# A change to a kernel

A Trainium2 kernel in raw Bass. Each change is traced through the code before it is run; then its result is given, and at the end why.

## The inputs

From the reference program:

~~~python
kernel_name = 'mk_macaron_d1_jaxref_r4_edfe48'
_drawn_inputs = setup_inputs
def setup_inputs(seed: int=0):
    np.random.seed(seed)
    _w = jnp.asarray
    def _L0_attn_setup():
        import jax, jax.numpy as jnp
        import numpy as np
        B, T, D = (2, 512, 256)
        H = 16
        HD = D // H
        WINDOW = 128
        N_GLOBAL = 1
        SCALE = 1.0 / np.sqrt(HD)
        def _attend_mask(T):
            idx = jnp.arange(T)
            dist = jnp.abs(idx[:, None] - idx[None, :])
            attend = dist <= WINDOW
            glb = idx < N_GLOBAL
            attend = attend | glb[:, None] | glb[None, :]
            return attend
        key = jax.random.key(seed)
        ks = jax.random.split(key, 5)
        scale_w = 1.0 / np.sqrt(D)
        return {'x': jax.random.normal(ks[0], (B, T, D), dtype=jnp.float32), 'Wq': jax.random.normal(ks[1], (D, D), dtype=jnp.float32) * scale_w, 'Wk': jax.random.normal(ks[2], (D, D), dtype=jnp.float32) * scale_w, 'Wv': jax.random.normal(ks[3], (D, D), dtype=jnp.float32) * scale_w, 'Wo': jax.random.normal(ks[4], (D, D), dtype=jnp.float32) * scale_w}
    _L0_attn_in = _L0_attn_setup()
    def _L0_ffn_setup():
        import jax, jax.numpy as jnp
        import numpy as np
        CAPACITY_FACTOR = 1.25
        key = jax.random.key(seed)
        ks = jax.random.split(key, 6)
        B, S, H, E = (4, 1024, 256, 8)
        scale = 1.0 / np.sqrt(H)
        return {'tokens': jax.random.normal(ks[0], (B, S, H), dtype=jnp.float32), 'gate_w': jax.random.normal(ks[1], (E, H), dtype=jnp.float32) * scale, 'w1': jax.random.normal(ks[2], (E, H, H), dtype=jnp.float32) * scale, 'b1': jax.random.normal(ks[3], (E, H), dtype=jnp.float32) * 0.01, 'w2': jax.random.normal(ks[4], (E, H, H), dtype=jnp.float32) * scale, 'b2': jax.random.normal(ks[5], (E, H), dtype=jnp.float32) * 0.01}
    _L0_ffn_in = _L0_ffn_setup()
    _d = {'L0_attn_x': _L0_attn_in['x'], 'L0_attn_Wq': _L0_attn_in['Wq'], 'L0_attn_Wk': _L0_attn_in['Wk'], 'L0_attn_Wv': _L0_attn_in['Wv'], 'L0_attn_Wo': _L0_attn_in['Wo'], 'L0_ffn_gate_w': _L0_ffn_in['gate_w'], 'L0_ffn_w1': _L0_ffn_in['w1'], 'L0_ffn_b1': _L0_ffn_in['b1'], 'L0_ffn_w2': _L0_ffn_in['w2'], 'L0_ffn_b2': _L0_ffn_in['b2']}
    _x0 = _d['L0_attn_x']
    _d['L0_attn_x'] = jax.random.normal(jax.random.fold_in(jax.random.key(seed), 1), (4, 2048, 256), dtype=_x0.dtype)
    del _x0
    return _d
def setup_inputs(seed=0):
    import zlib
    import numpy as np
    out = dict(_drawn_inputs(seed))
    spreads = {}
    factors = {}
    for name, (base, spread) in spreads.items():
        noise = np.random.default_rng([zlib.crc32(name.encode()), seed]).standard_normal(out[name].shape)
        drawn = base * np.exp(spread * noise) if base else spread * noise
        out[name] = jnp.asarray(drawn.astype(out[name].dtype))
    for name, factor in factors.items():
        out[name] = (out[name] * factor).astype(out[name].dtype)
    return out
~~~

## The kernel

This version passes the check below. Parts that the changes do not touch are left out, as marked.

~~~python
import concourse.bass as bass
from concourse import mybir
from contextlib import ExitStack
FP32 = mybir.dt.float32
BF16 = mybir.dt.bfloat16
I32 = mybir.dt.int32
ALU = mybir.AluOpType
ACT = mybir.ActivationFunctionType
AX = mybir.AxisListType
B, T, D = 4, 2048, 256
H, HD = 16, 16
E = 8
# ... lines 13 to 17 left out
P = 128
NT = T // P
KC = D // P
HG = 4
NG = H // HG
SP = 32
VW = HD + 1
WIN = 2 * WINDOW + SP
# ... lines 26 to 29 left out
C_IDENT = 0
# ... lines 31 to 36 left out
def build(nc, x, wqk, wback, wv, wo, gate, w1, b1, w2, b2, consts, x1, out):
    ctx = ExitStack()
    with ctx:
        def sb(name, shape, dt=FP32):
            return ctx.enter_context(nc.sbuf_tensor(name, shape, dt))
# ... lines 42 to 48 stand in the diff
        xn = sb("xn", [P, 4, D])
        wo_turned = sb("wo_turned", [P, KC, D])
        gate_fold = sb("gate_fold", [P, KC, E])
        gate_sum = sb("gate_sum", [P, E])
# ... lines 53 to 63 left out
        wv_sb = sb("wv_sb", [P, KC, D])
        wo_sb = sb("wo_sb", [P, KC, D])
        gate_sb = sb("gate_sb", [P, KC, E])
        con = sb("con", [P, C_END])
# ... lines 68 to 74 stand in the diff
        s0T = sb("s0T", [P, NT, H])
        row_max = sb("row_max", [P, 2, HG, NT])
        p0_arg = sb("p0_arg", [P, NT, HG])
        p0 = sb("p0", [P, 2, NT, HG])
# ... lines 79 to 105 left out
        ident = con[:, C_IDENT:C_IDENT + P]
        band = [con[:, C_BAND + i * WIN:C_BAND + (i + 1) * WIN] for i in range(3)]
        pick = con[:, C_PICK:C_PICK + NG * SP].rearrange("p (g c) -> p g c", g=NG)
        diag = con[:, C_DIAG:C_DIAG + H * VW]
        rank = con[:, C_RANK:C_RANK + E]
        v_heads = v_sb[:, :, 0:H * VW].rearrange("p t (h c) -> p t h c", c=VW)
# ... lines 112 to 118 stand in the diff
                 "peak_ready", "peak0_ready", "sg_ready", "pg_ready", "pg_pads",
# ... lines 120 to 126 stand in the diff
        sems = {n: ctx.enter_context(nc.semaphore(n)) for n in names}
        nums = [s.num for s in sems.values()]
        assert max(nums) - min(nums) + 1 == len(nums)
        S = sems
# ... lines 131 to 228 left out
        def experts(src, dst, flags):
# ... lines 230 to 239 left out
            with nc.Fori(0, N // 512) as c:
                norm_tokens(load=lambda sp: sp.dma_start(x_ring[0][:, :, :], chunk_of(src, c))
                            .then_inc(S["x_ring0"], 16))
                with nc.Fori(0, E) as e:
                    kept = nc.values_load(flags[0:1, bass.ds(e, 1)], min_val=0, max_val=1)
                    with nc.If(kept != 0):
                        with nc.Block() as block:
                            @block.sync
                            def _(sp):
                                for to, frm in ((w1_sb, w1[bass.ds(e, 1)].rearrange("o p k n -> p (o k) n")),
# ... lines 250 to 252 left out
                                    sp.dma_start(to, frm).then_inc(S["setup_in"], 16)
# ... lines 254 to 281 left out
                            def _(dve):
                                dve.wait_ge(S["pool_step"], 1)
                                for t in range(4):
                                    dve.wait_ge(S["pe_step"], KC + t + 1)
                                    dve.scalar_tensor_tensor(out=x_ring[0][:, t, :], in0=banks[2 + t][:, 0:D],
                                                             scalar=weight[:, t:t + 1], in1=x_ring[0][:, t, :],
                                                             op0=ALU.mult, op1=ALU.add)
                        reset()
                with nc.Block() as block:
                    @block.sync
                    def _(sp):
                        sp.dma_start(chunk_of(dst, c), x_ring[0][:, :, :]).then_inc(S["stored"], 16)
# ... lines 294 to 310 stand in the diff
            opens, begins, ends = {}, {}, {}
            def opening(step, quarter, *event):
                opens.setdefault(4 * step + quarter, []).append(event)
            def begin(step, quarter, *event):
                begins.setdefault(4 * step + quarter, []).append(event)
            def end(step, quarter, *event):
                ends.setdefault(4 * step + quarter, []).append(event)
            def norm(i, step):
                for t in range(4):
                    opening(step + 3, t, "NORM", i, t)
                for p in range(2):
                    begin(step + 4, 3, "XT", i, p)
                    opening(step + 5, 0, "XT_IN", i, p)
                begin(step + 7, 2, "GATE", i)
                opening(step + 7, 3, "GATE_IN", i)
            order = []
# ... lines 327 to 333 stand in the diff
                if phase == "EARLY":
                    end(step - 4 if b else -24, 0, "LOAD", i)
                else:
                    late = step - 4
                    end(late - 1, 0, "LOAD", i)
                    for p in range(2):
                        begin(late, 1, "TURN_ATTN", i, p)
# ... lines 341 to 353 left out
            for n in range(NG * nb):
                for c in range(4):
# ... lines 356 to 360 left out
                    opening(t, done, "PIECE1", n, c)
                    end(t, done, "REST", n, c)
                    opening(t, done + 2, "PIECE2", n, c)
                    end(t, done + 2, "PIECE3", n, c)
                    end(t + 5, 3, "STACK", n, c)
                end(NT * n + NT - 1, 3, "KEY0", n)
                begin(NT * n + NT, 0, "TURN_MAX", n)
# ... lines 368 to 375 stand in the diff
                    for part in range(4):
                        if u < 7:
                            begin(r + 10 + 2 * u, part, "VALUES", b, u, part)
                        else:
                            begin(r + 23, 1 + part // 2, "VALUES", b, u, part)
                    if u < 7:
                        opening(r + 11 + 2 * u, 0, "VALUES_IN", b, u)
# ... lines 383 to 385 left out
                for stage, t in enumerate((-5, -1, 3, 7, 11, 15, 23, 27, 31) if b else (1, 3, 5, 7, 9, 11, 23, 27, 31)):
                    for part in range(FIRST_PARTS[stage]):
                        begin(r + t, 3 + part // 2, "FIRST", b, stage, part)
                    late = (FIRST_PARTS[stage] + 1) // 2
# ... lines 390 to 392 left out
            if first:
# ... lines 394 to 396 left out
                for half in range(2):
                    begin(2 + 4 * half, 3, "FOLD", half)
                    opening(3 + 4 * half, 0, "FOLD_IN", half)
                last = max(max(opens), max(ends)) // 4 + 1
                for part, at in enumerate((NT * NG * nb + 1, last)):
                    for op in range(ROUTE_OPS[part]):
                        end(at, 4 * op + 3 if part == 0 else op, "ROUTE", part, op)
                end(last, ROUTE_OPS[1], "COUNT")
            return order, opens, begins, ends
# ... lines 406 to 415 stand in the diff
            steps = range(min(ends) // 4, max(max(opens), max(ends)) // 4 + 1)
            events = []
            for k in steps:
                pv, b = k - LAG_PV, k - LAG_B
                for h in range(HG):
# ... lines 421 to 437 stand in the diff
            for now, event in enumerate(events):
                kind = event[0]
                if kind in FILLS:
                    key = event[:-1] if kind in PARTED else event
                    if key not in place:
                        free = [i for i in range(2) if emptied[i] is not None]
# ... lines 444 to 453 left out
        def attend(nb, dram, batch_at, tiles_at, first):
            order, events, place = schedule(nb, first)
# ... lines 456 to 465 left out
            def bank_of(*key):
                return misc[place[key][0]]
            def filled(*key):
                m, n = place[key]
                return S[f"misc_full{m}"], n + 1
            def emptied(*key):
                m, n = place[key]
                return S[f"misc_free{m}"], n + 1
            def claim(pe, *key):
                m, n = place[key]
                if n:
                    pe.wait_ge(S[f"misc_free{m}"], n)
            def full_sem(*key):
                return S[f"misc_full{place[key][0]}"]
            def free_sem(*key):
                return S[f"misc_free{place[key][0]}"]
# ... lines 482 to 501 left out
            def route_view(part):
                first_tile, end_tile = ROUTE_TILES[part]
# ... lines 504 to 513 left out
            with nc.Block() as block:
                @block.sync
                def _(sp):
# ... lines 517 to 530 left out
                    for kind, *n in events:
# ... lines 532 to 553 left out
                        elif kind == "STACK":
# ... lines 555 to 560 left out
                            for piece, ready in enumerate(("piece1_ready", "piece2_ready", "piece3_ready")):
                                sp.wait_ge(S[ready], i + 1)
                                for t in range(TERMS):
                                    at = slice(HD * t, HD * (t + 1))
# ... lines 565 to 586 left out
                def _(pe):
# ... lines 588 to 591 left out
                    for kind, *n in events:
# ... lines 593 to 600 left out
                            last.then_inc(full_sem("XT", i, p), 1)
                        elif kind == "GATE":
# ... lines 603 to 611 left out
                            for t in range(4):
                                for k in range(KC):
                                    for s in range(4):
                                        at = P * t + SP * s
# ... lines 616 to 621 left out
                            last.then_inc(full_sem("GATE", i), 1)
# ... lines 623 to 642 left out
                            last.then_inc(full_sem("FOLD", half), 1)
# ... lines 644 to 655 left out
                            last.then_inc(full_sem("TURN_ATTN", i, p), 1)
# ... lines 657 to 670 left out
                                last.then_inc(full_sem("PROJECT", i, p), 1)
                        elif kind == "QK":
                            g, c, part = n
                            half, k = divmod(part, KC)
                            if part == 0:
                                if g == 0 and c == 0 and first:
                                    pe.wait_ge(S["wqk_ready"], 1)
                                pe.wait_ge(*emptied("XT", early_index[g // NG, c], 1))
                                claim(pe, "QK", g, c)
                            for s in range(4):
                                at = 512 * c + 256 * half
# ... lines 682 to 685 left out
                            if part == 3:
                                last.then_inc(full_sem("QK", g, c), 1)
                        elif kind == "VALUES":
                            b, u, part = n
                            t, k = divmod(part, KC)
                            if part == 0:
                                pe.wait_ge(*emptied("XT", early_index[b, u // 2], 1))
                                claim(pe, "VALUES", b, u)
                            for s in range(4):
                                at = (2 * u + t) * P + SP * s
# ... lines 696 to 698 left out
                            if part == 3:
                                last.then_inc(full_sem("VALUES", b, u), 1)
                        elif kind == "FIRST":
                            b, stage, part = n
                            m = bank_of("FIRST", b, stage)
                            if stage == 0:
                                pe.wait_ge(*emptied("XT", early_index[b, 0], 1))
                                claim(pe, "FIRST", b, stage)
                                for g in range(NG):
                                    for k in range(KC):
                                        for s in range(4):
                                            at = slice(SP * s, SP * (s + 1))
                                            last = pe.matmul(m[at, g:g + 1], wqk_sb[:, g, k, at], xnT[:, k, 0:1],
                                                             start=(k == 0), stop=(k == KC - 1))
                            elif stage == 1:
                                pe.wait_ge(*emptied("FIRST", b, 0))
                                pe.wait_ge(S["wback_in"], 32 * (b + 1))
                                claim(pe, "FIRST", b, stage)
                                for k in range(KC):
                                    for g in range(NG):
                                        for s in range(4):
                                            at = k * P + SP * s
# ... lines 721 to 723 left out
                            elif stage == 2:
                                half, k = divmod(part, KC)
                                if part == 0:
                                    pe.wait_ge(*emptied("FIRST", b, 1))
                                    pe.wait_ge(*emptied("XT", early_index[b, 3], 1))
                                    claim(pe, "FIRST", b, stage)
                                for g in range(4):
                                    at = 512 * g + 256 * half
# ... lines 732 to 734 left out
                            elif stage == 3:
                                pe.wait_ge(*emptied("FIRST", b, 2))
# ... lines 737 to 740 left out
                            elif stage == 4:
                                pe.wait_ge(S["peak_ready"], b + 1)
                                claim(pe, "FIRST", b, stage)
                                last = pe.transpose(m[0:1, 0:P], small[:, 0:1], ident)
                            elif stage == 5:
                                pe.wait_ge(*emptied("FIRST", b, 4))
                                claim(pe, "FIRST", b, stage)
                                last = pe.matmul(m[:, 0:H], ones[0:1, :], small[0:1, 32:32 + H],
# ... lines 749 to 755 stand in the diff
                            elif stage == 7:
                                if part == 0:
                                    pe.wait_ge(S["pg_ready"], b + 1)
                                    pe.wait_ge(S["pg_pads"], b + 1)
                                    pe.wait_ge(*emptied("VALUES", b, NT // 2 - 1))
                                    claim(pe, "FIRST", b, stage)
# ... lines 762 to 765 left out
                            elif stage == 8:
                                pe.wait_ge(*emptied("FIRST", b, 7))
# ... lines 768 to 770 left out
                            if part == FIRST_PARTS[stage] - 1:
                                last.then_inc(full_sem("FIRST", b, stage), 1)
# ... lines 773 to 788 left out
                        elif kind == "TURN_MAX":
# ... lines 790 to 792 left out
                            pe.transpose(bank_of("TURN_MAX", g)[0:NT * HG, 0:P],
                                         row_max[:, g % 2, :, :].rearrange("p h t -> p (h t)"), ident)\
                              .then_inc(full_sem("TURN_MAX", g), 1)
                        elif kind == "B":
# ... lines 797 to 804 left out
                            if i >= len(b_ring):
                                pe.wait_ge(S["exp_ready"], i - len(b_ring) + 1)
                            for s in range(4):
                                start, final = max(c0, SP * s), min(c1, SP * s + WIN)
                                last = pe.matmul(
                                    b_ring[i % len(b_ring)][SP * s:SP * (s + 1), start:final],
                                    k_stack[g % 2][0:SROWS, h, WINDOW + P * j + SP * s:WINDOW + P * j + SP * (s + 1)],
                                    q_stack[g % 2][0:SROWS, h, P * (j - 1) + start:P * (j - 1) + final],
# ... lines 813 to 834 stand in the diff
                            pe.wait_ge(S["route_step"], sum(ROUTE_OPS))
                            for i, (array, more) in enumerate(((0, False), (1, True), (2, False))):
                                to = b_ring[0][0:1, 0:E] if array == 0 else b_ring[0][0:1, E:2 * E]
# ... lines 838 to 851 stand in the diff
                        act.wait_ge(S["pads_ready"], 1)
                    for kind, *n in events:
                        if kind == "NORM":
                            i, t = n
                            if t == 0:
                                act.wait_ge(S["shift_ready"], i + 1)
                                if early_count[i]:
                                    act.wait_ge(*filled("XT", early[early_count[i] - 1], 1))
# ... lines 860 to 862 left out
                        elif kind == "FOLD_IN":
                            half, = n
                            act.wait_ge(*filled("FOLD", half))
                            if half == 0:
                                act.activation(wo_turned[:, :, :],
                                               bank_of("FOLD", 0)[:, :].rearrange("p (k n) -> p k n", k=KC), ACT.Copy)\
                                   .then_inc(free_sem("FOLD", 0), 1)
                            else:
                                act.activation(gate_sum[:, :], bank_of("FOLD", 1)[:, E * KC:E * (KC + 1)], ACT.Copy)\
                                   .then_inc(S["fold_ready"], 1)
                                act.activation(gate_fold[:, :, :], bank_of("FOLD", 1)[:, 0:E * KC]
                                               .rearrange("p (k e) -> p k e", k=KC), ACT.Copy)\
                                   .then_inc(free_sem("FOLD", 1), 1)
                        elif kind == "XT_IN":
                            i, p = n
                            act.wait_ge(*filled("XT", i, p))
                            act.activation(turned(i)[:, :, 2 * P * p:2 * P * (p + 1)],
                                           bank_of("XT", i, p)[:, :].rearrange("p (k n) -> p k n", k=KC),
                                           ACT.Copy).then_inc(free_sem("XT", i, p), 1)
                        elif kind == "TURN_ATTN_IN":
                            i, p = n
                            _, _, b, c = order[i]
                            if c == 0 and p == 0:
                                act.wait_ge(S["peak_ready"], min(b + 2, nb))
                            act.wait_ge(*filled("TURN_ATTN", i, p))
                            act.activation(attnT[:, p, :, :],
                                           bank_of("TURN_ATTN", i, p)[:, :].rearrange("p (k n) -> p k n", k=KC),
                                           ACT.Copy).then_inc(free_sem("TURN_ATTN", i, p), 1)
                        elif kind == "PIECE1":
# ... lines 892 to 895 left out
                            act.wait_ge(*filled("QK", g, c))
                            act.activation(pieces[i % 2][:, 0, :], bank_of("QK", g, c)[:, :], ACT.Copy)\
                               .then_inc(S["piece1_ready"], 1)
                        elif kind == "PIECE2":
                            g, c = n
                            i = 4 * g + c
                            act.wait_ge(*emptied("QK", g, c))
                            act.activation(pieces[i % 2][:, 1, :], rest[:, :], ACT.Copy)\
                               .then_inc(S["piece2_ready"], 1)
                        elif kind == "VALUES_IN":
                            b, u = n
                            act.wait_ge(*filled("VALUES", b, u))
                            act.activation(v_heads[:, 2 * u:2 * u + 2, :, 0:HD],
                                           bank_of("VALUES", b, u)[:, :].rearrange("p (t h c) -> p t h c", t=2, c=HD),
                                           ACT.Copy).then_inc(free_sem("VALUES", b, u), 1)
                        elif kind == "FIRST_OUT":
                            b, stage = n
                            act.wait_ge(*filled("FIRST", b, 2))
                            act.activation(strip_rows, bank_of("FIRST", b, 2)[:, :], ACT.Copy)\
                               .then_inc(free_sem("FIRST", b, 2), 1)
                        elif kind == "FIRST_IN" and n[1] == 5:
                            b, stage = n
                            act.wait_ge(*emptied("FIRST", b, 5))
                            act.activation(pgT[:, :, 0:H], sg_arg, ACT.Exp, scale=LOGIT_SCALE)\
                               .then_inc(S["pg_ready"], 1)
                        elif kind == "EXP0":
                            g, = n
                            act.wait_ge(S["p0_arg_ready"], g + 1)
                            if g >= 2:
                                act.wait_ge(S["glob_ready"], 4 * (g - 1))
                            act.activation(p0[:, g % 2, :, :], p0_arg[:, :, :], ACT.Exp,
                                           scale=LOGIT_SCALE).then_inc(S["p0_ready"], 1)
                        elif kind == "B":
# ... lines 929 to 936 stand in the diff
                                           ACT.Exp, scale=LOGIT_SCALE).then_inc(S["exp_ready"], 1)
                        elif kind == "K_ONES":
                            h, = n
                            act.activation(k_stack[1][KROWS:SROWS, h, :].rearrange("p (a b) -> p a b", b=P),
                                           ones[KROWS:SROWS, :].unsqueeze(1)
                                           .to_broadcast([SROWS - KROWS, (T + 2 * WINDOW) // P, P]),
                                           ACT.Copy).then_inc(S["k_ones1"], 1)
                        elif kind == "ROUTE" and n[1] == 1:
                            part, _ = n
# ... lines 946 to 964 stand in the diff
                            _, phase, b, c = order[i]
                            tiles = slice(4 * c, 4 * c + 4)
                            pool.wait_ge(S["moments_ready"], 4 * i + 4)
                            if i:
# ... lines 969 to 986 left out
                            else:
                                late = i - early_count[i]
                                pool.tensor_tensor(mean_move[:, :], mean_var[:, i % 2, :, 0], neg_mean[:, b % 2, tiles],
                                                   ALU.add).then_inc(S["move_ready"], 1)
# ... lines 991 to 995 left out
                                pool.wait_ge(S["moved"], 2 * late + 1)
                                pool.wait_ge(*emptied("GATE", i))
                                pool.tensor_tensor(late_move[:, :, :], late_raw[:, late_at(i), :, :], late_move[:, :, :],
                                                   ALU.subtract).then_inc(S["moved"], 1)
                                pool.wait_ge(S["moved"], 2 * late + 2)
# ... lines 1001 to 1004 left out
                        elif kind == "BASE":
                            i, = n
                            _, _, b, c = order[i]
                            pool.wait_ge(*emptied("GATE", early_index[b, c]))
                            pool.wait_ge(S["shift_ready"], early_index[b, c] + 1)
                            late = i - early_count[i]
                            if late == 0 and first:
                                pool.wait_ge(S["fold_ready"], 1)
                            if late >= 2:
                                pool.wait_ge(*emptied("GATE", late_index[divmod(late - 2, 4)]))
# ... lines 1015 to 1023 left out
                        elif kind == "FIRST" and n[1] == 2 and n[2] == 0:
                            b, stage, part = n
                            pool.wait_ge(*filled("FIRST", b, 1))
                            pool.memset(pgT[:, :, H:SP], 0.0).then_inc(S["pg_pads"], 1)
                        elif kind == "CUT":
                            n, = n
                            g, j = divmod(n, NT)
                            pool.wait_ge(S["exp_ready"], HG * (n + 1))
                            if j > 0:
                                part = probs[:, j % 4, :, 0:P]
                                pool.affine_select(out=part, in_=part, compare_op=ALU.is_ge, fill=0.0,
                                                   base=0, pattern=[[0, HG], [1, P]],
                                                   channel_multiplier=-1).then_inc(S["band_ready"], 1)
                            if j < NT - 1:
                                part = probs[:, j % 4, :, 2 * P:3 * P]
                                pool.affine_select(out=part, in_=part, compare_op=ALU.is_ge, fill=0.0,
                                                   base=0, pattern=[[0, HG], [-1, P]],
                                                   channel_multiplier=1).then_inc(S["band_ready"], 1)
                        elif kind == "GLOB":
# ... lines 1043 to 1049 left out
                            at = VW * HG * (g % NG)
# ... lines 1051 to 1057 left out
                def _(dve):
# ... lines 1059 to 1067 left out
                    for kind, *n in events:
# ... lines 1069 to 1082 left out
                        elif kind == "ROUTE":
# ... lines 1084 to 1118 left out
                            else:
                                at = slice(0, 64) if part == 0 and op == 17 else slice(64, 112) if part == 0 else slice(0, 16)
# ... lines 1121 to 1138 left out
                        elif kind == "GATE_IN":
# ... lines 1140 to 1145 left out
                                   .then_inc(free_sem("GATE", i), 1)
                            else:
                                late = i - early_count[i]
# ... lines 1149 to 1153 left out
                                   .then_inc(free_sem("GATE", i), 1)
# ... lines 1155 to 1161 left out
                               .then_inc(free_sem("PROJECT", i, p), 1)
# ... lines 1163 to 1168 left out
                            dve.tensor_tensor(rest[:, :], bank_of("QK", g, c)[:, :], pieces[i % 2][:, 0, :],
                                              ALU.subtract).then_inc(free_sem("QK", g, c), 1)
                        elif kind == "FIRST_IN":
                            b, stage = n
                            m = bank_of("FIRST", b, stage)
                            done = free_sem("FIRST", b, stage)
# ... lines 1175 to 1184 left out
                            elif stage == 2:
                                dve.wait_ge(*emptied("FIRST", b, 2))
                                dve.tensor_reduce(small[:, 0:1], strip_rows, AX.X, ALU.max)\
                                   .then_inc(S["peak_ready"], 1)
                            elif stage == 3:
                                turned_rows = m[:, :].rearrange("p (c g e) -> p g c e", c=4, g=4)
                                dve.tensor_copy(s0T[:, :, :].rearrange("p (g c) h -> p g c h", g=4),
                                                turned_rows[:, :, :, H:2 * H]).then_inc(S["s0_ready"], 1)
# ... lines 1193 to 1198 left out
                            elif stage == 5:
                                dve.wait_ge(*emptied("FIRST", b, 3))
                                dve.tensor_tensor(sg_arg, sg_arg, m[:, 0:H].unsqueeze(1).to_broadcast([P, NT, H]),
                                                  ALU.subtract).then_inc(done, 1)
                            elif stage == 6:
                                if b:
                                    dve.wait_ge(S["glob_ready"], 4 * NG * b)
                                dve.tensor_copy(v0_all[:, :], m[:, 0:H * VW]).then_inc(done, 1)
                            elif stage == 7:
                                dve.tensor_tensor(masked_o0, m[:, 0:H * VW], diag, ALU.mult).then_inc(done, 1)
                            elif stage == 8:
                                dve.tensor_copy(o0_row, m[0:1, 0:H * VW]).then_inc(done, 1)
                                dve.wait_ge(*emptied("FIRST", b, 8))
                                heads = o0_row.rearrange("p (h c) -> p h c", c=VW)
                                dve.reciprocal(small[0:1, 48:48 + H], heads[:, :, HD]).then_inc(S["row_recip"], 1)
# ... lines 1214 to 1217 left out
                        elif kind == "KEY0":
# ... lines 1219 to 1221 left out
                            head = HG * (g % NG)
# ... lines 1223 to 1235 left out
                        elif kind == "MAX":
                            g, = n
                            head = HG * (g % NG)
                            if g:
                                dve.wait_ge(S["max_stacked"], MAX_STACKED * g)
                                dve.wait_ge(S["p0_ready"], g)
                            dve.wait_ge(*filled("TURN_MAX", g))
# ... lines 1243 to 1246 left out
                            dve.scalar_tensor_tensor(out=neg_rest[:, :], in0=top, scalar=-1.0,
                                                     in1=neg_max[0][:, :], op0=ALU.mult, op1=ALU.subtract)\
                               .then_inc(free_sem("TURN_MAX", g), 1)
                            dve.wait_ge(*emptied("TURN_MAX", g))
# ... lines 1251 to 1255 left out
                            dve.tensor_tensor(
                                p0_arg[:, 1:NT, :], s0T[:, 1:NT, head:head + HG],
                                row_max[:, g % 2, :, 1:NT].rearrange("p h t -> p t h"), ALU.subtract)\
                               .then_inc(S["p0_diff"], 1)
# ... lines 1260 to 1284 stand in the diff
                                .rearrange("p t (h c) -> p t h c", c=HD),
                                o_add[:, :, :, 0:HD],
                                recip[:, :, :].unsqueeze(3).to_broadcast([P, 4, HG, HD]), ALU.mult)\
                               .then_inc(S["attn_ready"], 1)
                            if g % NG == NG - 1 and quartet == 0:
                                dve.wait_ge(S["attn_ready"], n + 1)
# ... lines 1291 to 1370 left out
~~~

## The check

Each version is built for the chip and then run in the instruction-level simulator with its race detector on. The run must end, and the outputs must be finite and agree with the reference within bounds. A version can fail by a data race, a semaphore race, a deadlock, NaN or inf, wrong values, a read of memory that it has not written, or a refusal by the build. The simulator fills memory that was never written with NaN and refuses most reads of bytes that still belong to an earlier tile.

## Change 1, to the kernel above

~~~diff
--- before.py
+++ after.py
@@ -42,7 +42,7 @@
         q_stack = [sb(f"q_stack{i}", [P, HG, T], BF16) for i in range(2)]
         k_stack = [sb(f"k_stack{i}", [P, HG, T + 2 * WINDOW], BF16) for i in range(2)]
         xnT = sb("xnT", [P, KC, T])
-        v_sb = sb("v_sb", [P, NT, H * VW + SP - VW])
+        v_sb = sb("v_sb", [P, NT, H * VW])
         probs = sb("probs", [P, 4, HG, 3 * P])
         attn = sb("attn", [P, NT, D])
         x_ring = [sb(f"x_ring{i}", [P, 4, D]) for i in range(3)]
@@ -68,7 +68,6 @@
         ones = sb("ones", [P, P])
         neg_half = sb("neg_half", [P, 4])
         v0_all = sb("v0_all", [P, H * VW])
-        o_raw = sb("o_raw", [P, 4 * P])
         o_add = sb("o_add", [P, 4, HG, VW])
         glob_term = sb("glob_term", [P, 4, HG, VW])
         recip = sb("recip", [P, 4, HG])
@@ -112,7 +111,7 @@
         banks = [ctx.enter_context(nc.psum_tensor(f"bank{i}", [P, 512], FP32)) for i in range(8)]
         a_ring, b_ring, o_bank, misc = banks[0:3], banks[3:5], banks[5], banks[6:8]
         names = ["setup_in", "wo_in", "x_first0", "x_first1", "x_first2", "x_first3", "x_ring0", "x_ring1", "x_ring2",
-                 "wqk_ready", "pads_ready", "k_ones", "v_pads", "wback_in",
+                 "wqk_ready", "pads_ready", "k_ones", "v_ones", "wback_in",
                  "stats_ready", "moments_ready", "eps_added", "rstd_ready", "shift_ready", "xn_ready",
                  "base_ready", "move_ready", "moved", "fold_ready",
                  "misc_full0", "misc_full1", "misc_free0", "misc_free1",
@@ -120,7 +119,7 @@
                  "row_copied", "row_recip", "row_ready", "first_row", "s0_ready",
                  "piece1_ready", "piece2_ready", "piece3_ready", "stack0", "stack1", "stack2", "stack3",
                  "a_full", "a_free", "key0_ready", "max_piece", "max_rest", "max_stacked", "p0_diff",
-                 "p0_arg_ready", "p0_ready", "b_full", "exp_ready", "band_ready", "pv_done", "o_copied",
+                 "p0_arg_ready", "p0_ready", "b_full", "exp_ready", "band_ready", "pv_done", "recip_ready",
                  "glob_ready", "o_added", "attn_ready", "stored", "stored0", "stored1", "stored2",
                  "route_step", "route_exp", "counted", "compared", "found", "k_ones1",
                  "pe_step", "dve_step", "act_step", "pool_step"]
@@ -294,17 +293,16 @@
                         sp.wait_ge(S["stored"], 16)
                 reset()
         LAG_B, LAG_PV = NT + 4, NT + 7
-        LAG_TURN = LAG_PV + 4
+        LAG_OUT = LAG_PV + 4
         STACK_DMAS = 2 * TERMS
         MAX_STACKED = 16 * 3
+        O_COLS = HG * VW
+        PV_QUARTERS = ((1, 2, 3, 3), (0, 1, 2, 3), (0, 1, 2, 3), (0, 1, 2, 2))
         Q_TERMS = (0, 0, 1, 1, 0, 2)
         K_TERMS = (0, 1, 1, 0, 2, 0)
         def band_count(n):
             g, j = divmod(n, NT)
             return g * (2 * NT - 2) + min(1 + 2 * j, 2 * NT - 2)
-        def pv_count(n, part):
-            g, i = divmod(n, NT)
-            return g * (3 * NT - 2) + min(3 * i + part, 3 * NT - 2)
         def window(j):
             return (P if j == 0 else 0), (2 * P if j == NT - 1 else 3 * P)
         def stages(nb, first):
@@ -327,7 +325,7 @@
             for b in range(nb):
                 for c in range(4):
                     order.append((NT * NG * b - 20 + 4 * c if b else -16 + 2 * c, "EARLY", b, c))
-                    late = NT * NG * (b + 1) + (24 if b < nb - 1 else LAG_TURN - 15) + 4 * c
+                    late = NT * NG * (b + 1) + (24 if b < nb - 1 else LAG_OUT - 15) + 4 * c
                     order.append((late + 4, "LATE", b, c))
             order.sort(key=lambda item: item[0])
             for i, (step, phase, b, c) in enumerate(order):
@@ -368,8 +366,9 @@
                 opening(NT * n + NT, 1, "MAX", n)
                 opening(NT * n + NT + 1, 0, "EXP0", n)
                 for q in range(4):
-                    begin(LAG_TURN + NT * n + 4 * q, 0, "TURN", 4 * n + q)
-                    end(LAG_TURN + NT * n + 4 * q, 1, "OUT", 4 * n + q)
+                    opening(LAG_OUT + NT * n + 4 * q - 1, 3, "OUT_ADD", 4 * n + q)
+                    end(LAG_OUT + NT * n + 4 * q - 1, 3, "OUT_RECIP", 4 * n + q)
+                    end(LAG_OUT + NT * n + 4 * q, 1, "OUT_MULT", 4 * n + q)
             for b in range(nb):
                 r = NT * NG * b
                 for u in range(NT // 2):
@@ -406,10 +405,10 @@
         ROUTE_OPS = (19, 18)
         ROUTE_TILES = ((0, 112), (112, 128))
         FIRST_PARTS = (1, 1, 4, 1, 1, 1, 1, 4, 1)
-        FILLS = ("XT", "TURN_ATTN", "PROJECT", "QK", "TURN_MAX", "TURN", "VALUES", "FIRST", "GATE", "FOLD")
+        FILLS = ("XT", "TURN_ATTN", "PROJECT", "QK", "TURN_MAX", "VALUES", "FIRST", "GATE", "FOLD")
         PARTED = ("PROJECT", "QK", "VALUES", "FIRST")
         EMPTIED = {"XT_IN": "XT", "TURN_ATTN_IN": "TURN_ATTN", "PROJECT_IN": "PROJECT", "REST": "QK", "MAX": "TURN_MAX",
-                   "OUT": "TURN", "VALUES_IN": "VALUES", "FIRST_IN": "FIRST", "GATE_IN": "GATE", "FOLD_IN": "FOLD"}
+                   "VALUES_IN": "VALUES", "FIRST_IN": "FIRST", "GATE_IN": "GATE", "FOLD_IN": "FOLD"}
         def schedule(nb, first):
             order, opens, begins, ends = stages(nb, first)
             items = NT * NG * nb
@@ -421,17 +420,14 @@
                     events += opens.get(4 * k + h, [])
                     if 0 <= k < items:
                         events.append(("A", k, h))
-                    if 0 <= pv < items and h < 3:
-                        if 0 <= pv % NT + h - 1 < NT:
-                            events.append(("PV", pv, h))
-                        if h == 2 and pv % 4 == 3:
-                            events.append(("COPY_OUT", pv // 4))
+                    if 0 <= pv < items:
+                        events += [("PV", pv, head) for head in range(HG) if PV_QUARTERS[pv % 4][head] == h]
                     if 0 <= b < items:
                         events.append(("B", b, h))
                     events += begins.get(4 * k + h, []) + ends.get(4 * k + h, [])
                 if 0 <= b < items:
                     events.append(("CUT", b))
-                q, turn = divmod(k + 3 - LAG_TURN, 4)
+                q, turn = divmod(k + 3 - LAG_OUT, 4)
                 if turn == 0 and 0 <= q < items // 4:
                     events.append(("GLOB", q))
             place, count, emptied, at = {}, [0, 0], [-1, -1], {}
@@ -749,7 +745,7 @@
                                                  start=True, stop=True)
                             elif stage == 6:
                                 pe.wait_ge(*emptied("VALUES", b, 0))
-                                pe.wait_ge(S["v_pads"], 1)
+                                pe.wait_ge(S["v_ones"], 1)
                                 claim(pe, "FIRST", b, stage)
                                 last = pe.matmul(m[:, 0:H * VW], ones[0:1, :], v_sb[0:1, 0, 0:H * VW],
                                                  start=True, stop=True)
@@ -813,22 +809,25 @@
                                     start=True, stop=True)
                             last.then_inc(S["b_full"], 1)
                         elif kind == "PV":
-                            n, part = n
+                            n, h = n
                             g, i = divmod(n, NT)
-                            j = i - 1 + part
-                            if g % NG == 0 and part == 2 and j % 2 == 0 or n % (NG * NT) == 0 and part == 1:
-                                pe.wait_ge(*emptied("VALUES", g // NG, j // 2))
-                            pe.wait_ge(S["band_ready"], band_count(NT * g + j))
-                            start, final = part == 0 or i == 0 and part == 1, part == 2 or j == NT - 1
-                            if start and n % 4 == 0 and n:
-                                pe.wait_ge(S["o_copied"], n // 4)
-                            for h in range(HG):
-                                head = HG * (g % NG) + h
-                                last = pe.matmul(
-                                    o_bank[SP * h:SP * (h + 1), P * (i % 4):P * (i % 4 + 1)],
-                                    v_sb[:, j, VW * head:VW * head + SP],
-                                    probs[:, j % 4, h, P * (i - j + 1):P * (i - j + 2)],
-                                    start=start, stop=final)
+                            keys = range(max(i - 1, 0), min(i + 2, NT))
+                            if h == 0:
+                                if g % NG == 0 and (i == 0 or i % 2 == 1 and i + 1 < NT):
+                                    pe.wait_ge(*emptied("VALUES", g // NG, (i + 1) // 2))
+                                pe.wait_ge(S["band_ready"], band_count(NT * g + keys[-1]))
+                                if n % 4 == 0 and n:
+                                    pe.wait_ge(S["o_added"], n // 4)
+                            head = HG * (g % NG) + h
+                            to = O_COLS * (n % 4) + VW * h
+                            for j in keys:
+                                for s in range(4):
+                                    at = P * (i - j + 1) + SP * s
+                                    last = pe.matmul(
+                                        o_bank[SP * s:SP * (s + 1), to:to + VW],
+                                        probs[:, j % 4, h, at:at + SP],
+                                        v_sb[:, j, VW * head:VW * (head + 1)],
+                                        start=j == keys[0], stop=j == keys[-1])
                             last.then_inc(S["pv_done"], 1)
                         elif kind == "COUNT":
                             pe.wait_ge(S["exp_ready"], HG * NT * NG * nb)
@@ -838,14 +837,6 @@
                                 last = pe.matmul(to, ones[:, 0:1], counts[:, array, :],
                                                  start=array < 2, stop=not more)
                             last.then_inc(S["counted"], 1)
-                        elif kind == "TURN":
-                            n, = n
-                            pe.wait_ge(S["o_copied"], n + 1)
-                            claim(pe, "TURN", n)
-                            for i in range(4):
-                                last = pe.transpose(bank_of("TURN", n)[:, P * i:P * (i + 1)],
-                                                    o_raw[:, P * i:P * (i + 1)], ident)
-                            last.then_inc(full_sem("TURN", n), 1)
                 @block.scalar
                 def _(act):
                     if first:
@@ -929,8 +920,8 @@
                             n, h = n
                             g, j = divmod(n, NT)
                             c0, c1 = window(j)
-                            if n >= 4 and h == 0:
-                                act.wait_ge(S["pv_done"], pv_count(n - 3, 0))
+                            if n >= 4:
+                                act.wait_ge(S["pv_done"], HG * (n - 3) + h + 1)
                             i = HG * n + h
                             act.wait_ge(S["b_full"], i + 1)
                             act.activation(probs[:, j % 4, h, c0:c1], b_ring[i % len(b_ring)][:, c0:c1],
@@ -946,19 +937,12 @@
                             _, wide, _ = route_view(part)
                             act.wait_ge(S["route_step"], ROUTE_OPS[0] * part + 2)
                             act.activation(wide[1], wide[0], ACT.Exp).then_inc(S["route_exp"], 1)
-                        elif kind == "COPY_OUT":
-                            n, = n
-                            act.wait_ge(S["pv_done"], pv_count(4 * n + 3, 2))
-                            if n:
-                                act.wait_ge(*filled("TURN", n - 1))
-                            act.activation(o_raw[:, :], o_bank[:, :], ACT.Copy).then_inc(S["o_copied"], 1)
                 @block.gpsimd
                 def _(pool):
                     if first:
                         pool.memset(k_stack[0][KROWS:SROWS, :, :], 1.0).then_inc(S["k_ones"], 1)
                         pool.wait_ge(S["k_ones"], 1)
-                    pool.memset(v_heads[:, :, :, HD], 1.0)
-                    pool.memset(v_sb[:, :, H * VW:], 0.0).then_inc(S["v_pads"], 1)
+                    pool.memset(v_heads[:, :, :, HD], 1.0).then_inc(S["v_ones"], 1)
                     for kind, *n in events:
                         if kind == "RSTD":
                             i, = n
@@ -1260,25 +1244,28 @@
                             dve.memset(p0_arg[:, 0, :], MASKED)
                             dve.wait_ge(S["p0_diff"], g + 1)
                             dve.memset(p0_arg[0:1, 1, :], MASKED).then_inc(S["p0_arg_ready"], 1)
-                        elif kind == "OUT":
+                        elif kind == "OUT_ADD":
+                            n, = n
+                            dve.wait_ge(S["pv_done"], 4 * HG * (n + 1))
+                            dve.wait_ge(S["glob_ready"], n + 1)
+                            if n:
+                                dve.wait_ge(S["attn_ready"], n)
+                            dve.tensor_tensor(
+                                o_add[:, :, :, :].rearrange("p t h c -> p (t h c)"), o_bank[:, 0:4 * O_COLS],
+                                glob_term[:, :, :, :].rearrange("p t h c -> p (t h c)"), ALU.add)\
+                               .then_inc(S["o_added"], 1)
+                        elif kind == "OUT_RECIP":
+                            n, = n
+                            dve.wait_ge(S["o_added"], n + 1)
+                            dve.reciprocal(recip[:, :, :], o_add[:, :, :, HD]).then_inc(S["recip_ready"], 1)
+                        elif kind == "OUT_MULT":
                             n, = n
                             g, quartet = divmod(n, 4)
                             if g == 0:
                                 dve.wait_ge(*normed(early_index[0, quartet]))
                             elif g % NG == 0:
                                 dve.wait_ge(*filled("TURN_ATTN", late_index[g // NG - 1, quartet], 1))
-                            dve.wait_ge(*filled("TURN", n))
-                            dve.wait_ge(S["glob_ready"], n + 1)
-                            if n:
-                                dve.wait_ge(S["attn_ready"], n)
-                            dve.tensor_tensor(
-                                o_add[:, :, :, :].rearrange("p t h c -> p (t h) c"),
-                                bank_of("TURN", n)[:, :].rearrange("p (th c) -> p th c", c=SP)[:, :, 0:VW],
-                                glob_term[:, :, :, :].rearrange("p t h c -> p (t h) c"), ALU.add)\
-                               .then_inc(S["o_added"], 1)
-                            dve.wait_ge(S["o_added"], n + 1)
-                            dve.reciprocal(recip[:, :, :], o_add[:, :, :, HD]).then_inc(free_sem("TURN", n), 1)
-                            dve.wait_ge(*emptied("TURN", n))
+                            dve.wait_ge(S["recip_ready"], n + 1)
                             at = HG * HD * (g % NG)
                             dve.tensor_tensor(
                                 attn[:, 4 * quartet:4 * quartet + 4, at:at + HG * HD]
~~~

### Trace

**1. The diff in order.**
- `v_sb` loses 15 pad columns (287 to 272 per tile). `o_raw` is removed.
- Semaphore `v_pads` becomes `v_ones`, and `o_copied` becomes `recip_ready`.
- `LAG_TURN` becomes `LAG_OUT`, still 27. `O_COLS` = 68 and `PV_QUARTERS` are new, and `pv_count` is gone.
- `OUT` and `TURN` become `OUT_ADD`, `OUT_RECIP` and `OUT_MULT`. `TURN` and `OUT` leave `FILLS` and `EMPTIED`.
- PV is issued per head, and `COPY_OUT` is gone.
- FIRST stage 6 waits on `v_ones`.
- PV swaps operands: probs is stationary, `v_sb` is moving, and the output goes to `o_bank[32s.., to:to+17]`.
- The exp wait on `pv_done` is now per head.
- Pool does one memset of the ones column.
- DVE adds straight out of `o_bank`.

**2. Shapes and layout of PV.** The stationary operand is `probs[:, j%4, h, at:at+32]`, K=128 keys by M=32 queries. The moving operand is `v_sb` [128,17]. The output is [32,17], the sum over keys of probability times value. `to = 68*(n%4)+17*h`, so n%4=3, h=3 ends at 204+51+17=272, inside one 512-column bank. `o_add[P,4,HG,VW]` flattens as 68t+17h+c, the same order, and `glob_term` has the same shape. Partitions are 32s plus the query offset, so the result already has queries on partitions and no transpose is owed. Both operands are fp32 in SBUF and the output starts at partition 0/32/64/96. Legal.

**3. Which probs columns?** `at = 128*(i-j+1)+32s`. For i=0, keys are 0,1: j=0 reads 128..255 (window(0) writes 128..383) and j=1 reads 0..127. For i=7, keys 6,7,8 read 256.., 128.., 0... For i=15, keys are 14,15: j=14 reads 256.. and j=15 reads 128..255 (window(15) writes 0..255). Every column read is written by the exp.

**4. Accumulation bits.** Can one group's `start` wipe another open group? The order is j outer, s inner. Per the Trainium skill's PSUM page, the clear covers the bank on the quadrants written. With M=32 at 32s, the first j clears only quadrant s, and that quadrant holds one open group until its last j. The next head starts after the previous stopped, so finished columns keep their data and only lose bits. FIRST stage 0 prints the same k-outer, s-inner form with `start=(k == 0)`. Holds.

**5. `pv_done` numbering.** Each step issues one item with its four heads. Quarters (1,2,3,3), (0,1,2,3), (0,1,2,3), (0,1,2,2) never descend, so item m, head h is increment 4m+h+1. Every head has a quarter in 0..3, so none is dropped.

**6. Reusing a probs slot.** Exp (n,h) overwrites tile n-4, whose readers are items n-5, n-4 and n-3. `wait_ge(pv_done, HG*(n-3)+h+1)` is exactly item n-3, head h. For n=4, h=0 the wait is 5: item 1, head 0. Pool's cut of tile n-4 came before, since PV waited on a later `band_count`. At a group edge the wait is stricter than needed. Covered.

**7. Does that wait deadlock with the two-deep `b_ring`?** Exp (n,h) and PV (n-3,h) share a step: n+20. Worst case is (n-3)%4==0, with heads in quarters 1,2,3,3. PE issues B(n,0), then in q1 PV head 0 and B(n,1). B(n,1) needs `exp_ready` 4n, i.e. exp (n-1,3), which needs PV (n-4,3) from the previous step. B(n,2) in q2 needs exp (n,0), which needs PV (n-3,0) from q1. B(n,3) needs exp (n,1), whose PV was q2. B(n+1,0) and B(n+1,1) need exps (n,2) and (n,3), whose PVs were q3. All lie earlier on PE.

**8. Band wait.** `band_count(NT*g + keys[-1])`: tile 0 makes one increment and tiles 1 to 14 two each; tile 15 brings the total to 30. For i=0 the wait is 3, after tile 1's two cuts. For i=15 it is 30. CUT for tile n+1 stands two steps before PV n. CUT itself waits on all four exps, so the uncut middle third is ordered as well.

**9. `v_sb` producer.** Waits occur at i=0 for VALUES 0 (tiles 0,1), i=1 for VALUES 1 (2,3), i=3 for VALUES 2, and i=13 for VALUES 7 (14,15). i=2 needs tile 3, already waited for. i=15 adds no new tile. Next batch: VALUES u<7 begins at r+10+2u and the last old reader of tile 2u+1, item 2u+2, is at r+9+2u. For u=7 these are r+23 and r+22. ACT waits for the VALUES fill, and matmuls complete in program order, so the overwrite follows the old reads.

**10. Ones column.** Stage 6 waits on `v_ones` at step 23 q3, yet PV item 0 starts at step 23 q1. Is its read of column 16 ordered? It waited on `band_ready`; those increments come from Pool cuts placed after the memset. Each Pool core finishes its share of one instruction before the next, and an instruction completes only when all cores have, so a completed cut implies a completed memset. The memset now carries `v_ones` itself, so stage 6 is served. The removed pads were for 32-wide slices; head 15 now ends at 272 exactly.

**11. `o_bank` handover.** PV for quartet Q ends at step 4Q+26 by q2; `OUT_ADD` opens q3 with `wait_ge(pv_done, 16*(n+1))`, all sixteen groups. The next quartet's PV, step 4Q+27 q1, waits `o_added` at Q+1 before its first write. For n=4 that is 1. The PE write and DVE read of this bank are therefore disjoint in time, and all 272 columns read were written in all four quadrants.

**12. DVE chain.** `OUT_ADD` has one PSUM input and one SBUF input. It waits `glob_ready` n+1 (GLOB at step 4Q+24) and `attn_ready` n (`OUT_MULT` at 4Q+23), both earlier in the list. That latter wait frees `o_add` and `recip` from the previous multiply. `OUT_RECIP` waits `o_added` n+1. `OUT_MULT` waits `recip_ready` n+1 and keeps the `normed` and `TURN_ATTN` waits before writing attn. No same-engine read-after-write is bare.

**13. Waits removed.** ACT lost its `COPY_OUT` waits. They protected `o_raw`, now gone, and reading `o_bank`, now under DVE's wait. PE lost `o_copied` and a misc claim; `place` is rebuilt from the event list, so the counts of remaining fills stay consistent. The old TURN handshake also told PE of DVE progress, and `o_added` does so now. `attn_ready` still increments once per multiply.

**14. Names and unseen lines.** Two semaphore names replace two, so the contiguity assert is undisturbed. No printed line still uses `o_raw`, `v_pads`, `o_copied` or `pv_count`. Lines 79 to 105 (scratch views), GLOB's waits and the tail after `attn_ready` are left out; nothing printed points at a removed name. SBUF use shrinks.

**15. Weighing.** The riskiest access is the exp overwriting a probs slot per head while PE still runs that item's other heads; `act.wait_ge(S["pv_done"], HG * (n - 3) + h + 1)` closes it, and step 7 shows it cannot lock against `b_ring`. The bank handover is closed by `o_added`. No fault was found, so the forecast is a pass.

Verdict before the run: it passes the check (chance of passing: 91 in 100).

### Result

The version passed the check. It also gave the right result on a Trainium2 chip.

## Why change 1 passed

A near version failed with a data race:

~~~text
PsumBankConflict: PSUM bank conflict (core 0): DVE READ(bank5) and the earlier PE WRITE(bank5) both use PSUM bank 5, partitions 0-31, and nothing orders them: the earlier instruction is PE instruction #1291 and engine DVE is only synchronized with PE instructions through #1270.
Prior Instruction I-2800 :  PE Matmult out=[dt.float32@bank5_set+289:[[512, 32], [1, 17]]] in=[dt.float32@v_sb_set+833:[[4352, 128], [1, 17]], dt.float32@probs_set+5248:[[6144, 128], [1, 32]]] start_tensor_calc=True stop_tensor_calc=False tile_size=(128, 32) tile_position=(0, 0) 
[cut]
~~~

From that version to this one (the hunks that bear on the fault; 3 others are left out):

~~~diff
--- before.py
+++ after.py
@@ -297,6 +297,6 @@
         STACK_DMAS = 2 * TERMS
         MAX_STACKED = 16 * 3
-        O_SLOTS = 7
         O_COLS = HG * VW
+        PV_QUARTERS = ((1, 2, 3, 3), (0, 1, 2, 3), (0, 1, 2, 3), (0, 1, 2, 2))
         Q_TERMS = (0, 0, 1, 1, 0, 2)
         K_TERMS = (0, 1, 1, 0, 2, 0)
@@ -821,8 +817,8 @@
                                     pe.wait_ge(*emptied("VALUES", g // NG, (i + 1) // 2))
                                 pe.wait_ge(S["band_ready"], band_count(NT * g + keys[-1]))
-                                if n >= O_SLOTS:
-                                    pe.wait_ge(S["o_added"], (n - O_SLOTS) // 4 + 1)
+                                if n % 4 == 0 and n:
+                                    pe.wait_ge(S["o_added"], n // 4)
                             head = HG * (g % NG) + h
-                            to = O_COLS * (n % O_SLOTS) + VW * h
+                            to = O_COLS * (n % 4) + VW * h
                             for j in keys:
                                 for s in range(4):
@@ -1255,11 +1251,8 @@
                             if n:
                                 dve.wait_ge(S["attn_ready"], n)
-                            for tile, end_tile, slot in slots_of(n):
-                                count = end_tile - tile
-                                last = dve.tensor_tensor(
-                                    o_add[:, tile:end_tile, :, :].rearrange("p t h c -> p (t h c)"),
-                                    o_bank[:, O_COLS * slot:O_COLS * (slot + count)],
-                                    glob_term[:, tile:end_tile, :, :].rearrange("p t h c -> p (t h c)"), ALU.add)
-                            last.then_inc(S["o_added"], 1)
+                            dve.tensor_tensor(
+                                o_add[:, :, :, :].rearrange("p t h c -> p (t h c)"), o_bank[:, 0:4 * O_COLS],
+                                glob_term[:, :, :, :].rearrange("p t h c -> p (t h c)"), ALU.add)\
+                               .then_inc(S["o_added"], 1)
                         elif kind == "OUT_RECIP":
                             n, = n
~~~

The likeliest place to break was bank 5, which the new PV writes on PE and `OUT_ADD` reads on DVE. The PSUM page decides it: two engines on one bank and 32-partition quadrant collide even at disjoint columns, so the handover must cover the bank.

Here `if n % 4 == 0 and n: pe.wait_ge(S["o_added"], n // 4)` holds item 4 until the first `OUT_ADD` has finished. `dve.wait_ge(S["pv_done"], 4 * HG * (n + 1))` holds that read until all 16 groups of the quartet are written.

The near version used `O_SLOTS = 7` column slots and waited only `if n >= O_SLOTS`, for the earlier user of the slot. Items 4, 5 and 6 therefore had no `o_added` wait. Its message names a PE write at column 289 = 68*4 + 17*1, with `v_sb` offset 833 = 272*3 + 17: item 4, head 1, key tile 3. The conflicting DVE read is likely the first `OUT_ADD`, over slots 0 to 3. Its columns 0 to 271 are disjoint from column 289, yet lie in the same bank and quadrant. This version passed in the simulator and gave the right result on the chip.

The trace in hindsight. Step 11 decided it: item 4 waits for `o_added` 1, and the read waits for all sixteen groups. The per-head exp wait (step 6) and the `b_ring` order (step 7) recount correctly: exp (4,0) waits for `pv_done` 5, which is item 1, head 0. Step 14 rested partly on left-out lines, the scratch views and GLOB's waits; the pass settles that nothing there breaks this version under the check.

To carry over. When DVE starts reading a PSUM bank directly while PE keeps filling it, check that each PE write waits for the last DVE read of that bank and quadrant; disjoint column slots do not separate the two engines.
